# A change to a kernel

A Trainium2 kernel in raw Bass. Each change is traced through the code before it is run; then its result is given, and at the end why.

## The inputs

From the reference program:

~~~python
kernel_name = 'mk_perceiver_d1_seqx_r8_78c792'
~~~

The reference program's inputs, by name, type and shape:

~~~text
x: float32 [16, 64, 512]
ctx_4096: float32 [16, 128, 512]
L0_xattn_Wq: float32 [4096, 512]
L0_xattn_Wk: float32 [1024, 512]
L0_xattn_Wv: float32 [1024, 512]
L0_xattn_Wd: float32 [512, 4096]
L0_attn_Wq: float32 [512, 512]
L0_attn_bq: float32 [512]
L0_attn_Wk: float32 [512, 512]
L0_attn_bk: float32 [512]
L0_attn_Wv: float32 [512, 512]
L0_attn_bv: float32 [512]
L0_attn_Wo: float32 [512, 512]
L0_attn_bo: float32 [512]
L0_ffn_W_base: float32 [512, 512]
L0_ffn_b_base: float32 [512]
L0_ffn_W_gate: float32 [8, 512]
L0_ffn_W_thr: float32 [1, 512]
L0_ffn_b_thr: float32 [1]
L0_ffn_A: float32 [8, 16, 512]
L0_ffn_B: float32 [8, 512, 16]
~~~

## The kernel

This version passes the check below. Parts that the changes do not touch are left out, as marked.

~~~python
from contextlib import ExitStack
import concourse.bass as bass
from concourse import mybir
F32 = mybir.dt.float32
F32R = mybir.dt.float32r
ALU = mybir.AluOpType
ACT = mybir.ActivationFunctionType
AXX = mybir.AxisListType.X
P = 128
B, S, D = 16, 64, 512
KT = D // P
TOK = B * S
NT = TOK // P
HALF = TOK // 2
HB = B // 2
DH = 128
NKV = 8
REP = 4
# ... lines 19 to 24 left out
X_SCALE = float(DH) ** -0.5
# ... lines 26 to 28 left out
ST = 3
# ... lines 30 to 34 left out
NCONST = 322
K_TILES = [(0, 0), (1, 0), (2, 0), (3, 0), (0, 1), (1, 1), (2, 1), (3, 1),
# ... lines 37 to 42 stand in the diff
Q0 = NKT
def build(nc, x, ctxT, w_k, w_v, w_q, w_d, w_s, w_o, w_b, w_ag, w_eb, consts, bias_cols, bias_rows, b_thr,
          kscr, vscr, out):
    es = ExitStack()
    with es:
        def sem(name):
            return es.enter_context(nc.semaphore(name))
        def sb(stack, name, shape, dt=F32):
            return stack.enter_context(nc.sbuf_tensor(name, shape, dt))
        X = sb(es, "X", [P, NT, D])
        raw8 = sb(es, "raw8", [P, 8, 256])
        sm4 = [sb(es, f"sm{i}", [P, 512]) for i in range(4)]
        cst = sb(es, "cst", [P, NCONST])
# ... lines 56 to 70 left out
        t1 = [sb(es, f"t1{i}", [P, HALF]) for i in range(2)]
        sw = [sb(es, f"sw{i}", [P, HALF]) for i in range(2)]
# ... lines 73 to 77 left out
        cq = [sb(xs, f"cq{i}", [P, HALF]) for i in range(2)]
        u2 = sb(xs, "u2", [P, HALF])
        pc = sb(xs, "pc", [P, HALF])
        wdh = sb(xs, "wdh", [P, REP, D], F32R)
        wdl = sb(xs, "wdl", [P, REP, D], F32R)
# ... lines 83 to 90 left out
        wv1 = sb(p1, "wv1", [P, 2, KT, 512], F32R)
        wk = [sb(p1, f"wk{i}", [P, 2, KT, 256], F32R) for i in range(2)]
        sb(p1, "gap_p1", [P, 3 * 1024])
        wv0 = sb(p1, "wv0", [P, 2, KT, 512], F32R)
        sb(p1, "gap_p2", [P, 3 * 1024])
        cT = sb(p1, "cT", [P, KT, TOK])
        cxh = sb(p1, "cxh", [P, KT, TOK], F32R)
        cxl = sb(p1, "cxl", [P, KT, TOK], F32R)
        p1.close()
        wv = [wv0, wv1]
        f2 = ExitStack()
        sb(f2, "gap_f2", [P, 120 * 256])
        raw8b = sb(f2, "raw8b", [P, 8, 256])
        u2b = sb(f2, "u2b", [P, HALF])
# ... lines 105 to 110 stand in the diff
        wd7h = sb(ws7, "wd7h", [P, REP, D], F32R)
        wd7l = sb(ws7, "wd7l", [P, REP, D], F32R)
# ... lines 113 to 155 left out
        def pb(name):
            return es.enter_context(nc.psum_tensor(name, [P, 2, 512], F32))
        pj, sc, tp, pv = pb("pj"), pb("sc"), pb("tp"), pb("pv")
        s_const, s_cols, s_row, s_row2 = sem("s_const"), sem("s_cols"), sem("s_row"), sem("s_row2")
        s_x = [sem(f"s_x{i}") for i in range(4)]
        s_ctx = [sem(f"s_ctx{i}") for i in range(4)]
        s_w = [sem(f"s_w{i}") for i in range(2)]
# ... lines 163 to 172 left out
        chi, clo = sem("chi"), sem("clo")
        phi, plo_p, plo_d = sem("phi"), sem("plo_p"), sem("plo_d")
        kproj, vproj, vcp = sem("kproj"), sem("vproj"), sem("vcp")
        ln_cp, tdone, x7hi = sem("ln_cp"), sem("tdone"), sem("x7hi")
        x_done = sem("x_done")
        wsum, whi, wlo = sem("wsum"), sem("whi"), sem("wlo")
        stp, cadd, pcp = sem("stp"), sem("cadd"), sem("pcp")
        t1_done, swp, sin_done, rope = sem("t1_done"), sem("swp"), sem("sin_done"), sem("rope")
        wd_hi, wd_lo = sem("wd_hi"), sem("wd_lo")
# ... lines 182 to 212 left out
        k_bank = [pj[:, 0, :], pj[:, 1, :], tp[:, 0, :], tp[:, 1, :]]
        A_BANK, B_BANK, C_BANK, T_BANK = pj[:, 0, :], pj[:, 1, :], tp[:, 1, :], tp[:, 0, :]
# ... lines 215 to 221 left out
        def q_out(p, k):
            r, h = RES[k]
            return qr[:, h * HB:(h + 1) * HB, 2 * p + r, :]
        def bs(ap):
            return ap.rearrange("p (b s) -> p b s", s=S)
# ... lines 227 to 250 left out
        def ln_tmp(n):
            if n < NT:
                return cq[n % 2][:, :]
            return ((t1[1], sw[1], t1[0], sw[0]), sm4)[n // NT - 1][n % 4][:, :]
        def fin_bank(i):
            return (pj, pv, tp)[i // 2 % 3][:, i % 2, :]
# ... lines 257 to 262 stand in the diff
            def load_x(i):
                sp.dma_start(X[:, 2 * i:2 * i + 2, :], x[:, 2 * i:2 * i + 2, :]).then_inc(s_x[i], 16)
            def load_ctx(half, i):
# ... lines 266 to 277 stand in the diff
                sp.dma_start(kscr[g, :, h * HALF:(h + 1) * HALF], kst[ki % 2][:, :]).then_inc(s_ks[ki % 2], 16)
            def spill_v(vi):
                sp.wait_ge(vcp, vi + 1)
                g = 4 * (vi // NT)
                sp.dma_start(vscr[g:g + 4, :, vi % NT, :].rearrange("g p d -> p g d"),
                             vst[vi % 2][:, :].rearrange("p (g d) -> p g d", g=4)).then_inc(s_vs[vi % 2], 16)
            def load_q(n, p, raw=raw8):
                sp.dma_start(raw[:, 0:4, :].rearrange("p n c -> p (n c)"), w_q[n, p]).then_inc(s_rq, 16)
# ... lines 286 to 289 left out
            def load_d(g, i):
                sp.dma_start(rawd[i][:, :], w_d[g, i]).then_inc(s_rd[i], 16)
# ... lines 292 to 322 stand in the diff
            sp.wait_ge(vproj, NVT)
            for i in range(2):
                load_d(0, i)
            for i in range(2):
                sp.wait_ge(s_vs[i], 16 * NVT // 2)
# ... lines 328 to 334 stand in the diff
                    load_q(g + 2, 0)
                sp.wait_ge(scored, 4 * g + 4)
                load_kr(g + 1)
                for i in range(2):
                    sp.wait_ge(wd_lo, 2 * g + 1 + i)
                    load_d(g + 1, i)
                sp.wait_ge(pv_t, 4 * g + 2)
                load_vv(g + 1, 0)
                if not last:
                    sp.wait_ge(wlo, 4 * g + 10)
                    load_q(g + 2, 1)
                sp.wait_ge(pv_t, 4 * g + 4)
                load_vv(g + 1, 1)
# ... lines 348 to 374 left out
        def _(pool):
            pool.memset(x7[:, 0, 0, 0:640].bitcast(F32), 0.0).then_inc(warm_set, 1)
            pool.memset(mhalf[:, :], -0.5).then_inc(mh_set, 1)
            def ln_pow(grp):
# ... lines 379 to 389 stand in the diff
                                   ALU.mult).then_inc(sin_done, 1)
            def rope_add(par, n, o):
                pool.wait_ge(t1_done, n + 1)
                pool.wait_ge(sin_done, n + 1)
                pool.tensor_tensor(o, bs(t1[par][:, :]), bs(sw[par][:, :]), ALU.add).then_inc(rope, 1)
# ... lines 395 to 399 left out
            def w7_lo(m, p):
                pool.wait_ge(whi, m + 1)
                for i in range(2):
                    c = slice(i * 896, (i + 1) * 896)
                    pool.tensor_tensor(w7[p][:, 1, c], raw8[:, 1:8, :].rearrange("p n c -> p (n c)")[:, c],
                                       w7[p][:, 0, c].bitcast(F32), ALU.subtract).then_inc(wlo, 1)
            def subtract_max(n, c):
                pool.wait_ge(maxed, n + 1)
                s3 = bs(sm4[c][:, :])
                pool.tensor_tensor(s3, s3, per_group(mx[:, c, :], 8), ALU.subtract).then_inc(subbed, 1)
            def normalise(n, c):
                pool.wait_ge(recd, n + 1)
# ... lines 412 to 430 stand in the diff
                    normalise(4 * g + c, c)
                for c in range(2, 4):
                    subtract_max(4 * g + c, c)
                for p in range(2):
# ... lines 435 to 446 stand in the diff
            def late_lo(i):
                pool.wait_ge(lhi, i + 1)
                pool.tensor_tensor(late[i][2], late_raw(i), late[i][1].bitcast(F32), ALU.subtract).then_inc(llo, 1)
            def split_out(v):
                t, h = UNITS[v]
                pool.wait_ge(o_hi, v + 1)
                pool.tensor_tensor(al[:, t, h * HALF:(h + 1) * HALF], ot[v % 2][:, :],
# ... lines 454 to 469 stand in the diff
            late_lo(3)
            ln_pow(2)
# ... lines 472 to 474 left out
            ln_pow(3)
# ... lines 476 to 502 left out
            for i in range(NT):
                pool.wait_ge(ln_xn, 2 * NT + i + 1)
                pool.tensor_tensor(X[:, i, :], X[:, i, :], brow_b[:, :], ALU.add).then_inc(xbo, 1)
        @block.scalar
        def _(act):
            def hi(src, dst, s):
# ... lines 509 to 520 stand in the diff
                    if k % 2 == 0:
                        act.wait_ge(s_ctx[2 * half + k // 2], 16)
                    hi(cT[:, k, c], cxh[:, k, c], chi)
            def swap(par, src):
                act.activation(sw[par][0:64, :], src[64:128, :], ACT.Copy)
                act.activation(sw[par][64:128, :], src[0:64, :], ACT.Copy).then_inc(swp, 1)
            def swap_k(ki):
                act.wait_ge(t1_done, ki + 1)
                if ki >= 2:
                    act.wait_ge(rope, ki - 1)
                swap(ki % 2, k_bank[ki % 4])
            def ln_copy(n):
                act.wait_ge(ln_t, n + 1)
                act.activation(cT[:, :, n * P:(n + 1) * P], ln_bank(n).rearrange("p (k t) -> p k t", k=KT),
                               ACT.Copy).then_inc(ln_cp, 1)
            def v_copy(vi):
                act.wait_ge(vproj, vi + 1)
                if vi >= 2:
                    act.wait_ge(s_vs[vi % 2], 16 * (vi // 2))
                act.activation(vst[vi % 2][:, :], pv[:, vi % 2, :], ACT.Copy).then_inc(vcp, 1)
            def block_hi(i):
                if i < 2:
                    act.wait_ge(ln_cp, 4)
                elif i == 2:
                    act.wait_ge(ln_cp, NT)
                else:
                    act.wait_ge(tdone, (1, 3, 2, 4)[i - 3])
                if i == 5:
# ... lines 549 to 555 stand in the diff
            def part_copy(dst, n, bank):
                act.wait_ge(stp, n)
                act.activation(dst[:, :], bank, ACT.Copy).then_inc(pcp, 1)
            piece_hi(0)
# ... lines 560 to 590 stand in the diff
                if k == 2:
                    act.wait_ge(t1_done, n + 1)
                else:
                    act.wait_ge(cadd, ready)
                act.wait_ge(rope, n - 1)
                swap(par, src)
            part_copy(pc, 1, A_BANK)
            part_copy(pcb, 3, B_BANK)
            swap_q(0, Q0, 0, cq[0], 1)
            part_copy(u2, 5, A_BANK)
            part_copy(pc, 6, C_BANK)
            swap_q(1, Q0 + 1, 0, cq[1], 2)
            part_copy(u2b, 7, B_BANK)
            part_copy(pcb, 8, pv[:, 0, :])
            swap_q(0, Q0 + 2, 1, cq[0], 3)
# ... lines 606 to 612 stand in the diff
                act.wait_ge(subbed, n + 1)
                act.activation(sm4[c][:, :], sm4[c][:, :], ACT.Exp, scale=scale).then_inc(exped, 1)
            def p_copy(q, c):
                act.wait_ge(tp_t, q + 1)
                act.activation(pt[c % 2][:, :], T_BANK, ACT.Copy).then_inc(tp_c, 1)
            def c_hi(q, c):
                act.wait_ge(pv_t, q + 1)
                act.activation(by_bank(ch, c % 2), pv4, ACT.Copy).then_inc(pv_hi, 1)
# ... lines 621 to 623 left out
            def head(g, n, more, first=False):
                q = 4 * g
                def turn(p, k):
                    j = 3 * p + (0, 1, 0, 2)[k]
                    swap_q(k % 2, ri(2 * n + p, k), k, A_BANK if k == 2 else cq[j % 2], 6 * n + j + 1)
                exp(q, 0, X_SCALE)
                part_copy(pc, 14 * n + 1, A_BANK)
                exp(q + 1, 1, X_SCALE)
                act.wait_ge(stp, 14 * n + 2)
# ... lines 633 to 645 stand in the diff
                turn(0, 2)
                turn(0, 3)
                c_hi(q + 1, 1)
                part_copy(pc, 14 * n + 8, A_BANK)
                if more:
                    w7_hi(2 * n + 2, 0, 14 * n + 7)
                turn(1, 0)
                part_copy(u2, 14 * n + 10, A_BANK)
                p_copy(q + 2, 2)
                part_copy(pc, 14 * n + 11, C_BANK)
# ... lines 656 to 666 stand in the diff
            head(NKV - 2, NKV - 1, False)
            def late_hi(i):
                act.wait_ge(s_l[i % 2], 16 * (i // 2 + 1))
                act.activation(late[i][1], late_raw(i), ACT.Copy).then_inc(lhi, 1)
            def ln_hi_tile(n, also=None):
                i = n % NT
                act.wait_ge(ln_t, n + 1)
                src = ln_bank(n).rearrange("p (k t) -> p k t", k=KT)
# ... lines 675 to 677 left out
            def k_tile(v):
                t, h = UNITS[v]
                act.wait_ge(proj, ST * v + 1)
                src = bs(pj[:, (ST * v) % 2, :])
                for j in range(4):
                    r = slice(32 * j, 32 * j + 32)
                    last = act.activation(kb[v % 2][r, :, j % 2, :], src[r], ACT.Identity, bias=bcol[r, 1, t:t + 1])
                last.then_inc(pj_act, 1)
            def q_tile(v):
                t, h = UNITS[v]
                act.wait_ge(proj, ST * v + 2)
                src = bs(pj[:, (ST * v + 1) % 2, :])
# ... lines 690 to 693 left out
            def v_tile(v):
                act.wait_ge(proj, ST * v + 3)
                act.activation(vts[:, :], pj[:, (ST * v + 2) % 2, :], ACT.Copy).then_inc(pj_act, 1)
# ... lines 697 to 699 left out
            def out_hi(v):
                t, h = UNITS[v]
                act.wait_ge(ssel, SCH * v + SCH)
# ... lines 703 to 719 stand in the diff
                               scale=cst[:, C_PAR + par:C_PAR + par + 1]).then_inc(bq_done, 1)
            c_hi(q + 1, 1)
            late_hi(2)
            p_copy(q + 2, 2)
            c_hi(q + 2, 2)
            p_copy(q + 3, 3)
            late_hi(3)
# ... lines 727 to 770 left out
        def _(dve):
# ... lines 772 to 786 left out
            def stats_half(half):
                for i in range(4 * half, 4 * half + 4):
                    if i % 2 == 0:
                        dve.wait_ge(s_x[i // 2], 16)
                    dve.bn_stats(stats[:, i, :], X[:, i, :]).then_inc(dve_seq, 1)
                seq[0] += 4
                for i in range(4 * half, 4 * half + 4):
                    dve.wait_ge(dve_seq, seq[0] - 3 + i % 4)
                    dve.bn_aggr(mv[:, i, :], stats[:, i, :]).then_inc(dve_seq, 1)
                seq[0] += 4
                ln_eps(half)
            def ln_apply(n):
                i = n % NT
                if i % 4 == 0:
                    dve.wait_ge(ln_rstd, n // 4 + 1)
                if n < NT:
                    if n >= 2:
                        dve.wait_ge(ln_t, n - 1)
                elif n == NT:
                    dve.wait_ge(rope, Q0 + 8 * NKV)
                elif n >= NT + 4:
                    dve.wait_ge(ln_t, n - 3)
                if n == 2 * NT:
                    dve.wait_ge(pt_t, N_SS)
                dve.tensor_scalar(ln_tmp(n), X[:, i, :], mv[:, i, 0:1], rstd[:, i:i + 1],
                                  ALU.subtract, ALU.mult).then_inc(ln_xn, 1)
            def ln_lo(n):
                i = n % NT
                dve.wait_ge(ln_hi, n - NT + 1)
                dve.tensor_tensor(xl[:, :, i * P:(i + 1) * P], ln_bank(n).rearrange("p (k t) -> p k t", k=KT),
                                  xh[:, :, i * P:(i + 1) * P].bitcast(F32),
                                  ALU.subtract).then_inc(ln2_lo if n < 2 * NT else ln3_lo, 1)
            def ln_half(first):
# ... lines 820 to 823 left out
                ln_lo(first + 3)
            def ctx_lo(half, ks):
                for k in ks:
                    c = slice(half * HALF, (half + 1) * HALF)
                    dve.wait_ge(chi, KT * half + k + 1)
                    dve.tensor_tensor(cxl[:, k, c], cT[:, k, c], cxh[:, k, c].bitcast(F32),
# ... lines 830 to 842 stand in the diff
                                  ALU.mult).then_inc(t1_done, 1)
            def t1_k(ki):
                dve.wait_ge(kproj, ki + 1)
                if ki >= 2:
                    dve.wait_ge(rope, ki - 1)
                dve.tensor_tensor(bs(t1[ki % 2][:, :]), bs(k_bank[ki % 4]), rep(cst[:, C_COS:C_COS + S], HB),
                                  ALU.mult).then_inc(t1_done, 1)
            def block_lo(i):
                dve.wait_ge(x7hi, i + 1)
                dve.tensor_tensor(x7b(i, 1), x7src[i], x7b(i, 0).bitcast(F32), ALU.subtract).then_inc(x_done, 1)
            def w7_sum(m, raw=raw8):
                dve.wait_ge(s_rq, 16 * (m + 1))
                a21, a11, a12, a22, b1, b2, b3, b4 = (raw[:, i, :] for i in range(8))
                dve.tensor_tensor(b1, a21, a22, ALU.add).then_inc(wsum, 1)
                dve.tensor_tensor(b3, a11, a21, ALU.subtract).then_inc(wsum, 1)
                dve.wait_ge(wsum, 4 * m + 1)
# ... lines 859 to 864 stand in the diff
                    c = slice(i * 896, (i + 1) * 896)
                    dve.tensor_tensor(w7[p][:, 1, c], raw[:, 1:8, :].rearrange("p n c -> p (n c)")[:, c],
                                      w7[p][:, 0, c].bitcast(F32), ALU.subtract).then_inc(wlo, 1)
            def c_add(par, products, copies, was, bank, copy):
                dve.wait_ge(stp, products)
# ... lines 870 to 911 stand in the diff
            for p, (c, copy) in enumerate(((C_BANK, pc), (C2, pcb))):
# ... lines 913 to 932 stand in the diff
                s3 = bs(sm4[c][:, :])
                dve.wait_ge(scored, n + 1)
                dve.tensor_tensor(s3, bs(sc[:, c % 2, :]), mask3, ALU.add).then_inc(masked, 1)
                dve.wait_ge(masked, n + 1)
                dve.tensor_reduce(mx[:, c, :], s3, AXX, ALU.max).then_inc(maxed, 1)
            def mask_max_s(n):
                c = n % 4
                dve.wait_ge(scored, N_SM + n + 1)
                dve.tensor_tensor(sm4[c][:, :].rearrange("p (a n s) -> p a n s", a=2, s=S),
                                  sc[:, :, 0:256].rearrange("p a (n s) -> p a n s", s=S), mask4,
                                  ALU.add).then_inc(masked, 1)
                dve.wait_ge(masked, N_SM + n + 1)
                dve.tensor_reduce(mx[:, c, :], bs(sm4[c][:, :]), AXX, ALU.max).then_inc(maxed, 1)
            def sum_rec(n, c):
                dve.wait_ge(exped, n + 1)
                dve.tensor_reduce(zs[:, c, :], bs(sm4[c][:, :]), AXX, ALU.add).then_inc(summed, 1)
                dve.wait_ge(summed, n + 1)
                dve.reciprocal(rz[:, c, :], zs[:, c, :]).then_inc(recd, 1)
# ... lines 951 to 954 left out
            def wd_split(g, i, h, lo):
                dve.wait_ge(wd_hi, 2 * g + i + 1)
                c = slice(2 * i, 2 * i + 2)
                dve.tensor_tensor(lo[:, c].rearrange("p k c -> p (k c)"), rawd[i][:, :],
                                  h[:, c].rearrange("p k c -> p (k c)").bitcast(F32), ALU.subtract).then_inc(wd_lo, 1)
# ... lines 960 to 962 left out
            def head(g, n, more, first=False):
# ... lines 964 to 972 left out
                def t1_q(p, k):
# ... lines 974 to 977 left out
                    else:
                        j = (0, 1, 0, 2)[k]
                        dve.wait_ge(cadd, 3 * m + j + 1)
                        t1_mul(k % 2, ri(m, k), cq[(p + j) % 2][:, :])
                mask_max(q, 0)
                mask_max(q + 1, 1)
                sum_rec(q, 0)
                c_mix(0, 0)
                sum_rec(q + 1, 1)
                t1_q(0, 0)
# ... lines 988 to 1007 stand in the diff
                c_mix(1, 0)
                t1_q(1, 0)
                out_add(g, 2)
                out_add(g, 3)
# ... lines 1012 to 1022 stand in the diff
                if more:
                    out_add(g, 6)
                    out_add(g, 7)
            head(0, 1, True, True)
            with dve.Fori(1, NKV - 2) as g:
                head(g, g + 1, True)
            head(NKV - 2, NKV - 1, False)
# ... lines 1030 to 1081 left out
            def vc_copy(v):
                h = v % 2
                dve.wait_ge(vt_t, v + 1)
                src = tp[:, 0, :].rearrange("p (b t j d) -> p b t j d", b=4, t=2, j=2)
                dst = vc[h][:, :, :, :].rearrange("p (b o) t c -> p b o t c", o=2)
# ... lines 1087 to 1091 left out
            def select_out(n):
                v, c = n // SCH, n % SCH
                t, h = UNITS[v]
                src = pv[:, n % 2, 0:256].rearrange("p (b r q) -> p b r q", b=2, r=2)
# ... lines 1096 to 1184 left out
            for i in range(2):
                dve.wait_ge(hw_hi, i + 1)
                dve.tensor_tensor(htl[:, i * 512:(i + 1) * 512], sc[:, i, :],
                                  hth[:, i * 512:(i + 1) * 512].bitcast(F32), ALU.subtract).then_inc(hw_lo, 1)
            for i in range(NT):
                dve.wait_ge(fin_t, i + 1)
                dve.wait_ge(xbo, NT + i + 1)
                dve.tensor_tensor(X[:, i, :], X[:, i, :], fin_bank(i), ALU.add).then_inc(fin, 1)
        @block.tensor
        def _(pe):
# ... lines 1195 to 1199 left out
            def k_tile(ki):
                g, h = K_TILES[ki]
# ... lines 1202 to 1227 stand in the diff
                    for part, (a, r) in enumerate(((cxh, 0), (cxh, 1), (cxl, 0))):
                        last = pe.matmul(pv[:, vi % 2, :], a[:, k, tok], wv[gg][:, r, k, :],
                                         start=(k == 0 and part == 0), stop=(k == KT - 1 and part == 2))
                last.then_inc(vproj, 1)
            def ln1(n):
                if n >= 2:
                    pe.wait_ge(ln_cp, n - 1)
                ln_tile(n)
            def product(bank, p, w, xb, start, stop):
                for k in range(2):
                    wh, wl = (w7[p][:, i, w * 256 + k * P:w * 256 + (k + 1) * P] for i in range(2))
                    mh, ml = (x7[:, xb, i, k * HALF:(k + 1) * HALF] for i in range(2))
                    for part, (a, r) in enumerate(((wh, mh), (wh, ml), (wl, mh))):
                        last = pe.matmul(bank, a, r, start=(start and k == 0 and part == 0),
                                         stop=(stop and k == 1 and part == 2), skip_group_check=True)
                return last
# ... lines 1244 to 1257 stand in the diff
            for p, (a, c) in enumerate(((A_BANK, C_BANK), (A2, C2))):
                pe.wait_ge(wlo, 2 + 2 * p)
                pe.wait_ge(x_done, 2)
                if p:
                    pe.wait_ge(vcp, NVT)
                product(a, p, W_11, X_11, True, False).then_inc(stp, 1)
                product(c, p, W_12, X_21, True, True).then_inc(stp, 1)
            for p, (a, c) in enumerate(((A_BANK, C_BANK), (A2, C2))):
                pe.wait_ge(x_done, 5)
                pe.wait_ge(cadd, 1 + p)
# ... lines 1268 to 1310 left out
                last.then_inc(pv_t, 1)
            def out_x(g, j, banks=O_BANK, wh=wdh, wl=wdl):
# ... lines 1313 to 1322 stand in the diff
                last.then_inc(outx, 1)
            def head(g, n, more, first=False):
                def free(m):
                    pe.wait_ge(t1_done, ri(m - 1, 2) + 1)
# ... lines 1327 to 1330 left out
                pe.wait_ge(rope, Q0 + 6 if first else ri(m, 0))
# ... lines 1332 to 1334 left out
                pe.wait_ge(wlo, 2 * m + 2)
# ... lines 1336 to 1395 left out
            def proj_s(v, tile, first=0, end=3 * KT):
# ... lines 1397 to 1399 left out
                tok = slice(h * HALF, (h + 1) * HALF)
                if first == 0:
                    proj_s_free(k, t, h, tile)
                for m in range(first, end):
                    i, part = m // 3, m % 3
                    if k == 0:
                        i, part = (m // 2, m % 2 * 2) if m < 2 * KT else (m - 2 * KT, 1)
# ... lines 1407 to 1424 left out
            def proj_s_share(v, c):
                tiles = ([(v + 1, 2)] if 0 < v < NSU - 1 else []) + ([(v + 2, 0), (v + 2, 1)] if v + 2 < NSU else [])
                cuts = {3: (0, 9, 18, 27, 36), 2: (0, 0, 8, 16, 24), 1: (0, 6, 12, 12, 12), 0: (0,) * 5}[len(tiles)]
                for i, (n, tile) in enumerate(tiles):
                    first, end = (min(max(cuts[c + j] - 3 * KT * i, 0), 3 * KT) for j in range(2))
# ... lines 1430 to 1546 left out
            def out_s(i, first=0, end=3 * KT):
                if first == 0:
                    out_s_free(i)
                tok = slice(i * P, (i + 1) * P)
                for m in range(first, end):
                    k, part = m // 3, m % 3
                    if i == 4:
                        k, part = (m // 2, m % 2) if m < 2 * KT else (m - 2 * KT, 2)
# ... lines 1555 to 1597 left out
            def base(i):
# ... lines 1599 to 1608 left out
                tok = slice(i * P, (i + 1) * P)
# ... lines 1610 to 1614 left out
            def moe(i):
                tok = slice(i * P, (i + 1) * P)
# ... lines 1617 to 1655 left out
def kernel(x, ctx_4096, L0_xattn_Wq, L0_xattn_Wk, L0_xattn_Wv, L0_xattn_Wd, L0_attn_Wq, L0_attn_bq,
# ... lines 1657 to 1663 left out
    consts = np.zeros((P, NCONST), np.float32)
# ... lines 1665 to 1677 left out
    wq, wk, wv = (rows(w) for w in (L0_xattn_Wq, L0_xattn_Wk, L0_xattn_Wv))
    wd = rows(L0_xattn_Wd)
    w_k = np.stack([wk[:, :, 256 * j:256 * j + 256].reshape(P, -1) for j in range(4)])
    w_v = np.stack([wv[:, 2 * kp:2 * kp + 2, 512 * j:512 * j + 512].reshape(P, -1)
# ... lines 1682 to 1716 left out
~~~

## The check

Each version is built for the chip and then run in the instruction-level simulator with its race detector on. The run must end, and the outputs must be finite and agree with the reference within bounds. A version can fail by a data race, a semaphore race, a deadlock, NaN or inf, wrong values, a read of memory that it has not written, or a refusal by the build. The simulator fills memory that was never written with NaN and refuses most reads of bytes that still belong to an earlier tile.

## Change 1, to the kernel above

~~~diff
--- before.py
+++ after.py
@@ -37,6 +37,9 @@
            (4, 0), (5, 0), (4, 1), (5, 1), (6, 0), (7, 0), (6, 1), (7, 1)]
 NKT = len(K_TILES)
 NVT = 2 * NT
+PHASE1 = [("k", i) for i in range(4)] + [(t, i) for v in range(6) for t, i in
+                                         (("v", v), ("k", 4 + 2 * v), ("k", 5 + 2 * v))] + \
+         [("v", i) for i in range(6, NVT)]
 W_11, W_12, W_22, W_S1, W_S2, W_S3, W_S4 = range(7)
 X_11, X_21, X_22, X_T1, X_T2, X_T3, X_T4 = range(7)
 RES = [(0, 0), (1, 1), (1, 0), (0, 1)]
@@ -105,6 +108,9 @@
         pcb = sb(f2, "pcb", [P, HALF])
         f2.close()
         kst, vst = sm4[0:2], sm4[2:4]
+        pieces = [wk[0][:, :, :, :], wk[1][:, :, :, :], wv0[:, :, 0:2, :], wv0[:, :, 2:4, :],
+                  wk[0][:, :, :, :], wk[1][:, :, :, :], wv1[:, :, 0:2, :], wv1[:, :, 2:4, :]]
+        piece_src = [w_k[0], w_k[1], w_v[0], w_v[1], w_k[2], w_k[3], w_v[2], w_v[3]]
         raw2 = [raw8[:, 4 * i:4 * i + 4, :].rearrange("p n c -> p (n c)") for i in range(2)]
         ws7 = ExitStack()
         sb(ws7, "gap_w", [P, 58 * 256])
@@ -257,6 +263,7 @@
         def ri(m, k):
             return Q0 + 4 * m + k
         FIRST = [(0, 0), (1, 0), (0, 1), (1, 1), (0, 2), (1, 2), (0, 3), (1, 3)]
+        FIRST_DVE = (5, 7)
         block = es.enter_context(nc.Block())
         @block.sync
         def _(sp):
@@ -266,12 +273,7 @@
                 c = slice(half * HALF, (half + 1) * HALF)
                 sp.dma_start(cT[:, 2 * i:2 * i + 2, c], ctxT[:, 2 * i:2 * i + 2, c]).then_inc(s_ctx[2 * half + i], 16)
             def load_piece(j):
-                src = w_k[j] if j < 4 else w_v[j - 4]
-                if j in (2, 3):
-                    sp.wait_ge(plo_p, j - 1)
-                elif j >= 4:
-                    sp.wait_ge(plo_d, j - 3)
-                sp.dma_start(raw2[j % 2], src).then_inc(s_w[j % 2], 16)
+                sp.dma_start(raw2[j % 2], piece_src[j]).then_inc(s_w[j % 2], 16)
             def spill_k(ki):
                 g, h = K_TILES[ki]
                 sp.wait_ge(rope, ki + 1)
@@ -292,31 +294,37 @@
             load_piece(0)
             load_ctx(0, 0)
             load_ctx(0, 1)
-            sp.dma_start(cst[:, :], consts).then_inc(s_const, 16)
             load_piece(1)
             load_ctx(1, 0)
             load_ctx(1, 1)
+            sp.dma_start(cst[:, :], consts).then_inc(s_const, 16)
+            sp.wait_ge(plo_d, 1)
+            load_piece(2)
+            sp.wait_ge(plo_p, 1)
+            load_piece(3)
             for i in range(4):
                 load_x(i)
-            load_piece(2)
-            load_piece(3)
             sp.dma_start(bcol[:, :, :], bias_cols).then_inc(s_cols, 16)
             sp.dma_start(bthr[:, :], b_thr).then_inc(s_cols, 16)
             for ki in range(NKT):
                 spill_k(ki)
-                if ki in (4, 6, 8, 10):
-                    load_piece(4 + (ki - 4) // 2)
-                if ki == 14:
-                    sp.wait_ge(plo_d, 6)
+                if ki in (1, 2, 6, 8):
+                    j = {1: 4, 2: 5, 6: 6, 8: 7}[ki]
+                    sp.wait_ge(plo_d, j - 2)
+                    load_piece(j)
+                if ki == 12:
+                    sp.wait_ge(plo_d, 7)
                     load_q(0, 0)
-            for vi in range(NVT):
-                if vi == 5:
+                if ki % 2 == 0 and 2 <= ki <= 12:
+                    spill_v(ki // 2 - 1)
+            for vi in range(6, NVT):
+                spill_v(vi)
+                if vi == 8:
                     sp.wait_ge(wlo, 2)
                     load_q(0, 1)
-                elif vi == 11:
+                elif vi == 13:
                     sp.wait_ge(wlo, 4)
-                    load_q(1, 0)
-                spill_v(vi)
+                    load_q(1, 1)
             for i in range(2):
                 sp.wait_ge(s_ks[i], 16 * NKT // 2)
             load_kr(0)
@@ -328,7 +336,7 @@
             for i in range(2):
                 load_vv(0, i)
             sp.wait_ge(x_done, XD0)
-            load_q(1, 1, raw8b)
+            load_q(1, 0, raw8b)
             def head(g, last):
                 if not last:
                     sp.wait_ge(wlo, 4 * g + 8)
@@ -379,11 +387,10 @@
                 pool.wait_ge(ln_var, grp + 1)
                 c = slice(4 * (grp % 2), 4 * (grp % 2) + 4)
                 pool.tensor_tensor(rstd[:, c], veps[:, c], mhalf[:, c], ALU.pow).then_inc(ln_rstd, 1)
-            def wk_lo(j):
+            def piece_lo(j):
                 pool.wait_ge(phi, j + 1)
-                pool.tensor_tensor(wk[j][:, 1].rearrange("p k c -> p (k c)"), raw2[j],
-                                   wk[j][:, 0].rearrange("p k c -> p (k c)").bitcast(F32),
-                                   ALU.subtract).then_inc(plo_p, 1)
+                pool.tensor_tensor(pieces[j][:, 1], raw2[j % 2].rearrange("p (k c) -> p k c", k=pieces[j].shape[2]),
+                                   pieces[j][:, 0].bitcast(F32), ALU.subtract).then_inc(plo_p, 1)
             def rope_sin(par, n):
                 pool.wait_ge(swp, n + 1)
                 pool.tensor_tensor(bs(sw[par][:, :]), bs(sw[par][:, :]), rep(cst[:, C_SIN:C_SIN + S], HB),
@@ -412,19 +419,21 @@
                 s3 = bs(sm4[c][:, :])
                 pool.tensor_tensor(s3, s3, per_group(rz[:, c, :], 8), ALU.mult).then_inc(normed, 1)
             pool.wait_ge(mh_set, 1)
-            wk_lo(0)
-            wk_lo(1)
+            piece_lo(1)
             pool.wait_ge(s_const, 16)
             for ki in range(NKT):
                 rope_k(ki)
-                if ki in (5, 9):
-                    ln_pow((ki - 5) // 4)
+                if ki in (5, 7):
+                    ln_pow((ki - 5) // 2)
             for m in range(2):
                 w7_lo(m, m % 2)
             for i, (p, k) in enumerate(FIRST):
                 rope_sin(i % 2, Q0 + i)
-                rope_add(i % 2, Q0 + i, q_out(p, k))
-            def head(g, n, more):
+                if i not in FIRST_DVE:
+                    if i - 1 in FIRST_DVE:
+                        pool.wait_ge(rope, Q0 + i)
+                    rope_add(i % 2, Q0 + i, q_out(p, k))
+            def head(g, n, more, first=False):
                 for c in range(2):
                     subtract_max(4 * g + c, c)
                 for c in range(2):
@@ -435,12 +444,14 @@
                     for k in range(4):
                         rope_sin(k % 2, ri(2 * n + p, k))
                         rope_add(k % 2, ri(2 * n + p, k), q_out(p, k))
-                        if p == 0 and k == 1:
-                            for c in range(2, 4):
-                                normalise(4 * g + c, c)
-                        if p == 1 and k in (0, 3) and more:
-                            w7_lo(2 * n + 2 + k // 3, k // 3)
-            head(0, 1, True)
+                        if first and p == 0 and k == 0:
+                            w7_lo(3, 1)
+                    if p == 0:
+                        for c in range(2, 4):
+                            normalise(4 * g + c, c)
+                    if more:
+                        w7_lo(2 * n + 2 + p, p)
+            head(0, 1, True, True)
             with pool.Fori(1, NKV - 2) as g:
                 head(g, g + 1, True)
             head(NKV - 2, NKV - 1, False)
@@ -454,16 +465,16 @@
                                    ah[:, t, h * HALF:(h + 1) * HALF].bitcast(F32),
                                    ALU.subtract).then_inc(o_lo, 1)
             q = 4 * (NKV - 1)
-            late_lo(0)
             subtract_max(q, 0)
             subtract_max(q + 1, 1)
             normalise(q, 0)
             normalise(q + 1, 1)
             subtract_max(q + 2, 2)
             subtract_max(q + 3, 3)
-            late_lo(1)
             normalise(q + 2, 2)
             normalise(q + 3, 3)
+            late_lo(0)
+            late_lo(1)
             late_lo(2)
             pool.wait_ge(stp, 7 * N_PAIR)
             pool.memset(kb[0][:, :, :, :], 0.0).then_inc(zeroed, 1)
@@ -509,12 +520,7 @@
                 act.activation(dst, src, ACT.Copy).then_inc(s, 1)
             def piece_hi(j):
                 act.wait_ge(s_w[j % 2], 16 * (j // 2 + 1))
-                if j < 4:
-                    dst = wk[j % 2][:, 0].rearrange("p k c -> p (k c)")
-                else:
-                    kp = j % 2
-                    dst = wv[(j - 4) // 2][:, 0, 2 * kp:2 * kp + 2, :].rearrange("p k c -> p (k c)")
-                hi(raw2[j % 2], dst, phi)
+                hi(raw2[j % 2].rearrange("p (k c) -> p k c", k=pieces[j].shape[2]), pieces[j][:, 0], phi)
             def ctx_hi(half, ks):
                 c = slice(half * HALF, (half + 1) * HALF)
                 for k in ks:
@@ -549,7 +555,7 @@
                     act.wait_ge(vproj, NVT)
                 hi(x7src[i], x7b(i, 0), x7hi)
             def w7_hi(m, p, free, raw=raw8):
-                act.wait_ge(wsum, 4 * m + 4)
+                act.wait_ge(wsum, 4 * m + 4 if raw is raw8 else 16)
                 if free is not None:
                     act.wait_ge(stp, free)
                 hi(raw[:, 1:8, :].rearrange("p n c -> p (n c)"), w7[p][:, 0, :], whi)
@@ -560,31 +566,35 @@
             ctx_hi(0, range(KT))
             piece_hi(1)
             ctx_hi(1, range(KT))
-            for ki in range(NKT):
-                if ki == 5:
-                    act.wait_ge(kproj, 6)
-                    piece_hi(2)
-                elif ki == 8:
-                    act.wait_ge(kproj, 8)
-                    piece_hi(3)
-                elif ki in (9, 11, 13, 15):
-                    piece_hi(4 + (ki - 9) // 2)
-                swap_k(ki)
-                if ki >= 12:
-                    ln_copy(ki - 12)
-            for vi in range(NVT):
-                v_copy(vi)
-                if vi < 4:
-                    ln_copy(4 + vi)
-                elif vi < 8:
-                    block_hi(vi - 4)
-                elif vi == 9:
-                    block_hi(4)
-                if vi == 2:
+            for t, i in PHASE1:
+                if t == "k":
+                    if i == 6:
+                        act.wait_ge(kproj, 6)
+                        piece_hi(4)
+                    elif i == 8:
+                        act.wait_ge(kproj, 8)
+                        piece_hi(5)
+                    elif i in (9, 11):
+                        piece_hi((i + 3) // 2)
+                    swap_k(i)
+                    if i in (1, 2):
+                        piece_hi(i + 1)
+                    continue
+                v_copy(i)
+                if 4 <= i < 8:
+                    ln_copy(2 * i - 8)
+                    ln_copy(2 * i - 7)
+                if i == 6:
                     act.wait_ge(kproj, NKT)
                     w7_hi(0, 0, None)
-                elif vi == 8:
+                elif i == 8:
+                    block_hi(0)
+                    block_hi(1)
+                elif i in (9, 10):
+                    block_hi(i - 7)
+                elif i == 11:
                     w7_hi(1, 1, None)
+                    block_hi(4)
             block_hi(5)
             block_hi(6)
             def swap_q(par, n, k, src, ready):
@@ -606,7 +616,7 @@
             swap_q(1, Q0 + 3, 1, cq[1], 4)
             swap_q(0, Q0 + 4, 2, A_BANK, None)
             swap_q(1, Q0 + 5, 2, B_BANK, None)
-            w7_hi(2, 0, 13)
+            w7_hi(2, 0, 13, raw8b)
             swap_q(0, Q0 + 6, 3, cq[0], 5)
             swap_q(1, Q0 + 7, 3, cq[1], 6)
             def exp(n, c, scale):
@@ -633,13 +643,13 @@
                 wdhi(g, 0, wdh)
                 turn(0, 0)
                 wdhi(g, 1, wdh)
-                if first:
-                    w7_hi(3, 1, 14, raw8b)
                 part_copy(u2, 14 * n + 3, A_BANK)
                 exp(q + 2, 2, X_SCALE)
                 p_copy(q, 0)
                 part_copy(pc, 14 * n + 4, C_BANK)
                 exp(q + 3, 3, X_SCALE)
+                if first:
+                    w7_hi(3, 1, 14)
                 c_hi(q, 0)
                 turn(0, 1)
                 p_copy(q + 1, 1)
@@ -656,11 +666,11 @@
                 turn(1, 1)
                 c_hi(q + 2, 2)
                 p_copy(q + 3, 3)
-                turn(1, 2)
-                turn(1, 3)
-                c_hi(q + 3, 3)
                 if more:
                     w7_hi(2 * n + 3, 1, 14 * n + 14)
+                turn(1, 2)
+                c_hi(q + 3, 3)
+                turn(1, 3)
             head(0, 1, True, True)
             with act.Fori(1, NKV - 2) as g:
                 head(g, g + 1, True)
@@ -703,17 +713,17 @@
                 hi(ot[v % 2][:, :], ah[:, t, h * HALF:(h + 1) * HALF], o_hi)
             q, g = 4 * (NKV - 1), NKV - 1
             act.wait_ge(stp, 7 * N_PAIR)
-            late_hi(0)
             wdhi(g, 0, wd7h)
             wdhi(g, 1, wd7h)
             exp(q, 0, X_SCALE)
             exp(q + 1, 1, X_SCALE)
+            p_copy(q, 0)
+            c_hi(q, 0)
+            exp(q + 2, 2, X_SCALE)
+            p_copy(q + 1, 1)
+            exp(q + 3, 3, X_SCALE)
+            late_hi(0)
             late_hi(1)
-            exp(q + 2, 2, X_SCALE)
-            p_copy(q, 0)
-            exp(q + 3, 3, X_SCALE)
-            c_hi(q, 0)
-            p_copy(q + 1, 1)
             act.wait_ge(s_cols, 32)
             for par in range(2):
                 act.activation(bqm[:, par, :], bcol[:, 0, :], ACT.Copy,
@@ -830,13 +840,8 @@
                                       ALU.subtract).then_inc(clo, 1)
             def piece_lo(j):
                 dve.wait_ge(phi, j + 1)
-                if j < 4:
-                    dst = [wk[j % 2][:, i].rearrange("p k c -> p (k c)") for i in range(2)]
-                else:
-                    kp = j % 2
-                    dst = [wv[(j - 4) // 2][:, i, 2 * kp:2 * kp + 2, :].rearrange("p k c -> p (k c)")
-                           for i in range(2)]
-                dve.tensor_tensor(dst[1], raw2[j % 2], dst[0].bitcast(F32), ALU.subtract).then_inc(plo_d, 1)
+                dve.tensor_tensor(pieces[j][:, 1], raw2[j % 2].rearrange("p (k c) -> p k c", k=pieces[j].shape[2]),
+                                  pieces[j][:, 0].bitcast(F32), ALU.subtract).then_inc(plo_d, 1)
             def t1_mul(par, n, src):
                 dve.wait_ge(rope, n - 1)
                 dve.tensor_tensor(bs(t1[par][:, :]), bs(src), rep(cst[:, C_COS:C_COS + S], HB),
@@ -859,6 +864,12 @@
                 dve.tensor_tensor(b2, b1, a11, ALU.subtract).then_inc(wsum, 1)
                 dve.wait_ge(wsum, 4 * m + 3)
                 dve.tensor_tensor(b4, a12, b2, ALU.subtract).then_inc(wsum, 1)
+            def rope_add(i):
+                p, k = FIRST[i]
+                dve.wait_ge(t1_done, Q0 + i + 1)
+                dve.wait_ge(sin_done, Q0 + i + 1)
+                dve.wait_ge(rope, Q0 + i)
+                dve.tensor_tensor(q_out(p, k), bs(t1[i % 2][:, :]), bs(sw[i % 2][:, :]), ALU.add).then_inc(rope, 1)
             def w7_lo(m, p, raw):
                 dve.wait_ge(whi, m + 1)
                 for i in range(2):
@@ -870,42 +881,40 @@
                 dve.wait_ge(pcp, copies)
                 dve.wait_ge(swp, was)
                 dve.tensor_tensor(cq[par][:, :], bank, copy[:, :], ALU.add).then_inc(cadd, 1)
+            piece_lo(0)
             ctx_lo(0, range(KT))
             ctx_lo(1, range(KT))
             dve.wait_ge(s_const, 16)
             for ki in range(NKT):
                 t1_k(ki)
-                if ki in (2, 4):
-                    stats_half(ki // 2 - 1)
-                elif ki == 5:
-                    piece_lo(2)
-                elif ki in (8, 9, 11, 13, 15):
-                    piece_lo({8: 3, 9: 4, 11: 5, 13: 6, 15: 7}[ki])
-                if ki in (10, 11, 13, 14):
-                    ln_apply({10: 0, 11: 1, 13: 2, 14: 3}[ki])
-            ln_apply(4)
-            ln_apply(5)
+                if ki in (3, 5):
+                    stats_half((ki - 3) // 2)
+                elif ki in (1, 2, 6, 8, 9, 11):
+                    piece_lo({1: 2, 2: 3, 6: 4, 8: 5, 9: 6, 11: 7}[ki])
+                if ki in (11, 13):
+                    ln_apply(ki - 11)
+                    ln_apply(ki - 10)
+            for n in range(4, NT):
+                ln_apply(n)
             w7_sum(0)
-            ln_apply(6)
-            ln_apply(7)
             def mix(i):
                 b11, b21, b22, b12 = xblock(0, 0), xblock(1, 0), xblock(1, 1), xblock(0, 1)
                 o, p, q = ((b11, b12, b11), (b12, b22, b12), (b22, b22, b11), (b21, b21, b22))[i]
                 dve.tensor_tensor(o, p, q, ALU.subtract).then_inc(tdone, 1)
             block_lo(0)
+            block_lo(1)
             dve.wait_ge(ln_cp, NT)
             mix(0)
             mix(1)
-            w7_sum(1)
-            block_lo(1)
             block_lo(2)
             dve.wait_ge(tdone, 1)
             mix(2)
             dve.wait_ge(tdone, 3)
             mix(3)
             block_lo(3)
+            w7_sum(1)
+            block_lo(4)
             w7_sum(2)
-            block_lo(4)
             block_lo(5)
             block_lo(6)
             A2, C2 = B_BANK, pv[:, 0, :]
@@ -913,20 +922,23 @@
                 c_add(p, 2 + 2 * p, 1 + p, NKT, c, copy)
                 dve.wait_ge(cadd, 1 + p)
                 t1_mul(p, Q0 + p, cq[p][:, :])
-            w7_sum(3, raw8b)
             for p, (a, copy) in enumerate(((A_BANK, pc), (A2, pcb))):
                 c_add(p, 9 + p, 4 + 2 * p, Q0 + 1 + p, a, copy)
                 dve.wait_ge(cadd, 3 + p)
                 t1_mul(p, Q0 + 2 + p, cq[p][:, :])
+            w7_sum(3, raw8b)
             for p, a in enumerate((A_BANK, A2)):
                 dve.wait_ge(stp, 11 + p)
                 t1_mul(p, Q0 + 4 + p, a)
-            for p, (c, copy) in enumerate(((C_BANK, u2), (C2, u2b))):
-                c_add(p, 13 + p, 6, Q0 + 3 + p, c, copy)
-                dve.wait_ge(cadd, 5 + p)
-                t1_mul(p, Q0 + 6 + p, cq[p][:, :])
-                if p == 0:
-                    w7_lo(2, 0, raw8)
+            c_add(0, 13, 6, Q0 + 3, C_BANK, u2)
+            dve.wait_ge(cadd, 5)
+            t1_mul(0, Q0 + 6, cq[0][:, :])
+            rope_add(5)
+            c_add(1, 14, 6, Q0 + 4, C2, u2b)
+            dve.wait_ge(cadd, 6)
+            t1_mul(1, Q0 + 7, cq[1][:, :])
+            w7_lo(2, 0, raw8b)
+            rope_add(7)
             for i in range(2):
                 dve.wait_ge(s_vs[i], 16 * NVT // 2)
             def mask_max(n, c):
@@ -988,20 +1000,19 @@
                 mask_max(q + 2, 2)
                 mask_max(q + 3, 3)
                 if first:
-                    w7_lo(3, 1, raw8b)
-                    dve.wait_ge(wlo, 8)
+                    dve.wait_ge(wlo, 6)
                 wd_split(g, 0, wdh, wdl)
-                wd_split(g, 1, wdh, wdl)
                 c_mix(0, 1)
                 t1_q(0, 1)
                 c_lo(q, 0)
-                sum_rec(q + 2, 2)
-                sum_rec(q + 3, 3)
+                wd_split(g, 1, wdh, wdl)
                 t1_q(0, 2)
                 c_mix(0, 3)
                 t1_q(0, 3)
                 out_add(g, 0)
                 c_lo(q + 1, 1)
+                sum_rec(q + 2, 2)
+                sum_rec(q + 3, 3)
                 out_add(g, 1)
                 if more:
                     w7_sum(2 * n + 2)
@@ -1012,11 +1023,11 @@
                 c_mix(1, 1)
                 t1_q(1, 1)
                 c_lo(q + 2, 2)
+                if more:
+                    w7_sum(2 * n + 3)
                 t1_q(1, 2)
                 c_mix(1, 3)
                 t1_q(1, 3)
-                if more:
-                    w7_sum(2 * n + 3)
                 out_add(g, 4)
                 c_lo(q + 3, 3)
                 out_add(g, 5)
@@ -1202,26 +1213,34 @@
                 piece, c = g // 2, slice(g % 2 * P, (g % 2 + 1) * P)
                 tok = slice(h * HALF, (h + 1) * HALF)
                 w = wk[piece % 2]
-                if piece < 2:
-                    pe.wait_ge(plo_p, piece + 1)
-                else:
-                    pe.wait_ge(plo_d, piece - 1)
+                if piece == 1:
+                    pe.wait_ge(plo_p, 1)
+                elif ki:
+                    pe.wait_ge(plo_d, (1, None, 4, 5)[piece])
                 if h == 1:
                     pe.wait_ge(clo, 2 * KT)
                 if ki >= 4:
                     pe.wait_ge(t1_done, ki - 3)
                     pe.wait_ge(swp, ki - 3)
-                for k in range(KT):
+                order = [(k, part) for k in range(KT) for part in range(3)]
+                if ki == 0:
+                    order = [(k, part) for part in (0, 2, 1) for k in range(KT)]
+                for n, (k, part) in enumerate(order):
                     if ki == 0:
-                        pe.wait_ge(clo, k + 1)
-                    for part, (a, r) in enumerate(((0, cxh), (0, cxl), (1, cxh))):
-                        last = pe.matmul(k_bank[ki % 4], w[:, a, k, c], r[:, k, tok],
-                                         start=(k == 0 and part == 0), stop=(k == KT - 1 and part == 2))
+                        if n == 0:
+                            pe.wait_ge(phi, 1)
+                        if n == KT:
+                            pe.wait_ge(plo_d, 1)
+                        if part < 2:
+                            pe.wait_ge((chi, clo)[part], k + 1)
+                    a, r = ((0, cxh), (0, cxl), (1, cxh))[part]
+                    last = pe.matmul(k_bank[ki % 4], w[:, a, k, c], r[:, k, tok],
+                                     start=(n == 0), stop=(n == len(order) - 1))
                 last.then_inc(kproj, 1)
             def v_tile(vi):
                 gg, i = vi // NT, vi % NT
                 tok = slice(i * P, (i + 1) * P)
-                pe.wait_ge(plo_d, 4 + 2 * gg)
+                pe.wait_ge(plo_d, 3 + 4 * gg)
                 if vi >= 2:
                     pe.wait_ge(vcp, vi - 1)
                 for k in range(KT):
@@ -1244,14 +1263,14 @@
             pe.wait_ge(warm_set, 1)
             for _ in range(WARM_UP):
                 pe.matmul(pv[:, 0, :], x7[:, 0, 0, 0:P], x7[:, 0, 0, P:640], start=True, stop=True)
-            for ki in range(NKT):
-                k_tile(ki)
-                if ki >= 12:
-                    ln1(ki - 12)
-            for vi in range(NVT):
-                v_tile(vi)
-                if vi < 4:
-                    ln1(4 + vi)
+            for t, i in PHASE1:
+                if t == "k":
+                    k_tile(i)
+                else:
+                    v_tile(i)
+                    if 4 <= i < 8:
+                        ln1(2 * i - 8)
+                        ln1(2 * i - 7)
             A2, C2 = B_BANK, pv[:, 0, :]
             pe.wait_ge(t1_done, NKT)
             pe.wait_ge(swp, NKT)
@@ -1313,10 +1332,10 @@
                 h, i = j // 4, j % 4
                 if i % 2 == 0:
                     pe.wait_ge(pv_lo, 4 * g + 2 * h + i // 2 + 1)
-                if j == 0:
-                    pe.wait_ge(wd_lo, 2 * g + 2)
                 c, at = i // 2, i % 2 * REP
                 for r in range(REP):
+                    if j == 0 and r % 2 == 0:
+                        pe.wait_ge(wd_lo, 2 * g + r // 2 + 1)
                     for part, (a, w) in enumerate(((ch, wh), (cl, wh), (ch, wl))):
                         last = pe.matmul(banks[j], a[:, c, at + r, :], w[:, r, :],
                                          start=(r == 0 and part == 0), stop=(r == REP - 1 and part == 2))
~~~

### Trace

1. Diff in order.
   - `PHASE1`: a list interleaving k and v tiles.
   - `pieces`/`piece_src`: wk0, wk1, wv0 (two halves), wk0, wk1, wv1 (two halves).
   - `FIRST_DVE`: DVE performs rope additions 5 and 7.
   - SP: new load order, interleaved spills, `load_q(1,1)` into raw8 and `load_q(1,0)` into raw8b.
   - Pool: only piece 1's low part, `ln_pow` at ki 5/7, a moved normalise, `w7_lo(3,1)`, later `late_lo`.
   - ACT: PHASE1 loop, `w7_hi(2)` from raw8b, `w7_hi(3)` from raw8, reordered head and tail.
   - DVE: `piece_lo` 0,2..7, moved LN, sums, splits, rope_add.
   - PE: ki 0 order, weight waits, PHASE1, `wd_lo` split inside `out_x`.

2. Piece counts. DVE issues lows 0,2,3,4,5,6,7, so plo_d is 1..7; Pool gives plo_p=1 for piece 1. ACT issues highs 0,1, then 2 after k1, 3 after k2, 4 before k6, 5 before k8, 6 before k9, 7 before k11. Thus phi equals j+1 everywhere. Are raw2 slots free? Piece 2 waits plo_d 1, piece 3 plo_p 1, and j=4..7 wait `plo_d, j - 2` = 2,3,4,5, which are lows 2,3,4,5. Each low waited for its high, so both readers are done. `load_q(0,0)` waits plo_d 7.

3. Weight destinations. `piece_hi(4)` rewrites wk0 after kproj 6; tiles 0,1,4,5 are its readers. `piece_hi(5)` rewrites wk1 after kproj 8, covering 2,3,6,7. PE tiles 8–11 wait plo_d 4 and 12–15 wait 5, matching lows 4 and 5. `v_tile` waits `3 + 4 * gg`: 3 covers wv0's pieces 2 and 3; 7 covers wv1's. v0 precedes k4's wait for clo 8, but it reads tokens 0–127, and ki 0 waited clo 4. Later v tiles come after k4.

4. Tile 0. Order is part 0, 2, 1. Part 0 waits phi 1 and chi k+1; part 2 starts at n=4 with plo_d 1 and needs only cxh; part 1 waits clo k+1. Start is only n=0 and stop only n=11, one group in one bank. Tile 1 then waits plo_d 1, which covers wk0's low.

5. Shapes. `pieces[j].shape[2]` is 4 for wk (4×256) and 2 for a wv half (2×512), both 1024 like raw2. `w_v[0]`,`w_v[1]` go to wv0 halves as before. Operands are SBUF only.

6. Could SP's spills deadlock? spill_v(0) follows spill_k(2); vcp 1 needs swap_k(3), hence rope 2. At ki 6, spill_v(2) needs k7's swap, rope 6. At ki 12, spill_v(5) needs v5, after k13, rope 12. Every rope up to there needs at most spill_k(11) or earlier for a two-slot kst. v_copy(2) needs s_vs[0] 16, from spill_v(0). The same spacing holds at v15: s_vs[1] 112 comes from spill_v(13), issued before the wait for wlo 4.

7. LN. DVE applies 0,1 after t1_k(11), 2,3 after t1_k(13), the rest after 15. PE transposes 0,1 after v4 (before k12), 2,3 after v5, 4,5 after v6. `ln_apply(3)` waits ln_t 2, already possible before k12. `ln_apply(7)` waits ln_t 6, from ln1(5), which needs ln_cp 4, copied after v5. No circle. cT is rewritten only after PE's clo 8 wait and ln_t. `ln_pow` at 5 and 7 follow stats after t1_k(3) and t1_k(5).

8. Blocks. ACT gives x7hi 1,2 at v8, 3 at v9, 4 at v10, 5 at v11 after `w7_hi(1)`. DVE does lows 0,1, mixes 0,1, low 2, mixes 2,3, low 3, `w7_sum(1)`, low 4. `w7_hi(1)` needs wsum 8, before low 4, so no wait is circular. Each mix overwrites b11, b22, b21 after its low. `load_q(0,1)` waits wlo 2, from Pool, after whi 1 at v6. The kproj 16 wait stays in front of `w7_hi(0)`; destinations written after v8 or v9 before are now later.

9. Query weights swapped. Third load is q(1,1) in raw8, fourth q(1,0) in raw8b. `w7_sum(2)` uses raw8, `w7_sum(3)` raw8b. ACT's `w7_hi(2,0,13,raw8b)` waits wsum 16, and DVE's low uses raw8b into w7[0]: wlo 6. `w7_hi(3,1,14)` and Pool's low use raw8 into w7[1]: wlo 8. Data p matches slot p. Can s_rq 48 be met by the raw8b load? That load waits `x_done, XD0`; XD0 is left out. Values 6 or 7 put it after `w7_sum(2)`'s wait, since low 5 follows that sum. No printed line shows a smaller value.

10. wlo has two writers. Could Pool's 7,8 stand in for DVE's 5,6? ACT passes stp 17 before `w7_hi(3)`, and PE's products of m=2 wait wlo 6. So whi 4 comes after wlo 6; closed. SP's load into raw8 waits wlo 8.

11. rope has two writers. DVE add 5 waits rope Q0+5; Pool's add 6 waits Q0+6; DVE's add 7 waits Q0+7. Pool's next add (Q0+8) has no rope wait. It does wait t1_done Q0+9, which DVE increments after add 7. The Trainium skill's PSUM page calls the VectorE queue strict FIFO and says attached updates fire on completion, so Q0+8 precedes Q0+9. DVE add 5 needs sin_done Q0+6; the swap for it stands before `w7_hi(2)`. t1_mul of Q0+7 waits rope Q0+6, from the DVE add already issued. t1 read-after-write is held by `dve.wait_ge(t1_done, Q0 + i + 1)`. No cycle.

12. Head. Pool's `w7_lo(3,1)` needs whi 4; ACT reaches it after exp 3, whose subtraction Pool already issued. In later trips `w7_hi(2n+3)` waits stp 14n+14 before turn(1,2). Formerly turn(1,3), which needs the pair's last product, ran after turn(1,2); whether PE's last product needs that swap lies in omitted lines. The product goes to C_BANK while the swap reads A_BANK; the printed `free` waits on t1_done of the earlier pair. `w7_sum(2n+3)` needs `load_q(g+2,1)` after wlo 4g+10, Pool's low in p=0: available. sum_rec 2 and 3 come after `out_add(g,0)`; that hangs if PE transposes q+2 before out_x 0. ACT's p_copy(q+2) stands after product 14n+10, which suggests otherwise; PE order is omitted.

13. `out_x` waits wd_lo 2g+1 at r=0 and 2g+2 at r=2; wd_split i covers r 2i,2i+1. Exact. `dve.wait_ge(wlo, 6)` covers raw8b's last reader, DVE itself.

14. Tail. ACT now does c_hi(q) before exp(q+2); it needs normalise(q), which Pool issues before subtract_max(q+2). late_hi 0,1 precede Pool's late_lo 0,1 with counts in order. No circle appears.

15. No fault follows from printed lines. The riskiest access is DVE's rope_add 7 against ACT's next rewrite of sw[1], closed by rope reaching Q0+8 only after `dve.wait_ge(rope, Q0 + i)` and DVE's order before t1_done. The remaining doubt is the hidden PE order in head. The forecast is a pass.

Verdict before the run: it passes the check (chance of passing: 77 in 100).

### Result

The version passed the check. It also gave the right result on a Trainium2 chip.

## Why change 1 passed

A near version failed with a data race:

~~~text
RaceCondition: Single-core race (core 0)
READ(t11) without proper synchronization with prior op WRITE(t11) which is DVE instruction #99, but this READ is only synchronized with DVE instructions through #98.
Prior Instruction I-1995 : DVE TensorTensor wait:S[rope]>=22 out=[dt.float32@t11_set:[[512, 128], [1, 512]]] in=[dt.float32@cq1_set:[[512, 128], [1, 512]], dt.float32@cst_set+128:[[322, 128], [0, 8], [1, 64]]] op=AluOpType.mult  update:S[t1_done]++1
[cut]
~~~

From that version to this one:

~~~diff
--- before.py
+++ after.py
@@ -867,4 +867,5 @@
             def rope_add(i):
                 p, k = FIRST[i]
+                dve.wait_ge(t1_done, Q0 + i + 1)
                 dve.wait_ge(sin_done, Q0 + i + 1)
                 dve.wait_ge(rope, Q0 + i)
~~~

The easiest place to break was the handover of rotary additions 5 and 7 from Pool to DVE. Pool's `rope_add` waits on `t1_done` before reading `t1`. The DVE form writes `t1` and reads it on one engine, so the wait can look superfluous. This version keeps `dve.wait_ge(t1_done, Q0 + i + 1)`.

The near version lacks that line. `Q0` is 16, so `wait:S[rope]>=22` with input `cq1` and output `t11` is `t1_mul(1, Q0 + 7, cq[1][:, :])`, DVE #99. The unnamed reader is then likely `rope_add(7)`. Its `sin_done` 24 wait reaches back, through ACT's swap, only to `cadd` 6. That is the `c_add` just before #99, matching "only synchronized with DVE instructions through #98".

Addition 5 was covered without the line, because for `k == 2` the swap itself waits `t1_done, n + 1`.

The deciding rule comes from the message and the Trainium skill's Vector engine page: program order on DVE does not make a same-engine read-after-write safe. That page also says that one intervening DVE op removes the measured staleness. Two `w7_lo` operations lie between here, so harm to the near version on a chip is doubtful, and was not run. The version with the wait gave the right result on the chip.

The trace in hindsight. The forecast was right. Step 11 decided it: it found both writers of `rope` and closed the `t1` read with `dve.wait_ge(t1_done, Q0 + i + 1)`, the very line the near version lacks. Step 15 named the `sw[1]` rewrite as riskiest instead of that read. Steps 9 and 12 rested on left-out lines: the value of `XD0`, the PE order inside `head`, and the bank of the pair's last product. Step 6 assumed the `kst` reuse wait inside the omitted Pool lines. The pass settles that none of these deadlocks or races in the checked run, and the chip's output was right.

To carry over. When an operation moves onto the engine that produces its input, keep the wait on the producer's own semaphore. Check whether the other waits reach that producer or, as here for `k == 3`, only the instruction before it.
